# A change to a kernel

A Trainium2 kernel in Tile. Each change is traced through the code before it is run; then its result is given, and at the end why.

## The inputs

From the reference program:

~~~python
kernel_name = 'mk_perceiver_d1_seqx_r2_31ae89'
~~~

The reference program's inputs, by name, type and shape:

~~~text
x: float32 [16, 128, 512]
ctx_1024: float32 [16, 2048, 512]
L0_attn_Wq_down: float32 [512, 1024]
L0_attn_Wk_down: float32 [512, 1024]
L0_attn_Wv_down: float32 [512, 1024]
L0_attn_Wq_up_c: float32 [64, 16]
L0_attn_Wq_up_e: float32 [64, 16]
L0_attn_Wk_up_c: float32 [64, 16]
L0_attn_Wk_up_e: float32 [64, 16]
L0_attn_Wv_up: float32 [64, 32]
L0_attn_Wc: float32 [512, 512]
L0_ffn_Wr: float32 [8, 512]
L0_ffn_A: float32 [8, 64, 512]
L0_ffn_Bw: float32 [8, 512, 64]
~~~

## The kernel

This version passes the check below.

~~~python
import math
from contextlib import ExitStack
import numpy as np
import concourse.bass as bass
import concourse.tile as tile
from concourse import bacc, mybir
from concourse._compat import with_exitstack
from concourse.bass_utils import run_bass_kernel_spmd
F32 = mybir.dt.float32
F32R = mybir.dt.float32r
AF = mybir.ActivationFunctionType
ALU = mybir.AluOpType
AX = mybir.AxisListType
PSUM = bass.MemoryType.PSUM
DRAM = bass.MemoryType.DRAM
P = 128
B, S, V, D = 16, 128, 2048, 512
H, L, DH = 16, 64, 32
DE = DH // 2
E, R = 8, 64
KC = D // P
VC = V // 512
HC = H // 4
GB = 4
EPS = 1e-5
SCALE = 1.0 / math.sqrt(DH)
NEG = -1e30
C_ID, C_MASK, C_COS, C_SIN, C_RANK = 0, 128, 256, 272, 288
C_N = 296
POOL_T = (3, 7)
POOL_N = (3, 7)
AHEAD = 2
def constants():
    c = np.zeros((P, C_N), np.float32)
    c[:, C_ID : C_ID + P] = np.eye(P)
    c[:, C_MASK : C_MASK + P] = np.where(np.tril(np.ones((S, S), bool)), 0.0, NEG)
    inv = (1.0 / np.float32(10000.0) ** (np.arange(0, DE, 2, dtype=np.float32) / DE)).astype(np.float32)
    freqs = np.arange(S, dtype=np.float32)[:, None] * inv[None, :]
    emb = np.concatenate((freqs, freqs), axis=-1)
    c[:, C_COS : C_COS + DE] = np.cos(emb)
    c[:, C_SIN : C_SIN + DE] = np.sin(emb) * np.tile(np.array([-1.0, 1.0], np.float32), DE // 2)
    c[:, C_RANK : C_RANK + E] = np.arange(E, 0, -1)
    return c
class Split:
    def __init__(self, hi, lo):
        self.hi, self.lo = hi, lo
    def __getitem__(self, at):
        return Split(self.hi[at], self.lo[at])
    def flat(self, pattern):
        return Split(self.hi.rearrange(pattern), self.lo.rearrange(pattern))
@with_exitstack
def perceiver_block(ctx: ExitStack, tc: tile.TileContext, io: dict, out: bass.AP):
    nc = tc.nc
    const = ctx.enter_context(tc.tile_pool(name="const", bufs=1))
    sb = ctx.enter_context(tc.tile_pool(name="sb", bufs=1))
    ps = ctx.enter_context(tc.tile_pool(name="ps", bufs=1, space=PSUM))
    dram = ctx.enter_context(tc.tile_pool(name="dram", bufs=1, space=DRAM))
    BUFS = {
        "stage": 4, "ctx_hi": 5, "ctx_lo": 5, "sc": 2,
        "pT_hi": 2, "pT_lo": 2, "x": 2, "h": 1, "h1": 1, "hT_hi": 1, "hT_lo": 1, "hT1_hi": 1, "hT1_lo": 1, "x1": 3, "f2k": 2, "vv": 2,
        "qk": 1, "qT_hi": 1, "qT_lo": 1, "att": 3, "aT": 2,
    }
    def new(tag, shape, name, dt=F32):
        return sb.tile(shape, dt, tag=tag, name=name, bufs=BUFS.get(tag, 2))
    PBUFS = {
        "sc": 2, "trB": 1, "av": 1, "tr": 2, "acc": 2}
    def bank(tag, name):
        return ps.tile([P, 512], F32, tag=tag, name=name, bufs=PBUFS[tag])
    def new_split(tag, shape, name):
        return Split(
            new(f"{tag}_hi", shape, f"{name}_hi", F32R), new(f"{tag}_lo", shape, f"{name}_lo", F32R)
        )
    def split(dst, src, low=None):
        nc.scalar.copy(dst.hi, src)
        (low or nc.vector).tensor_tensor(dst.lo, src, dst.hi.bitcast(F32), ALU.subtract)
    def product(acc, a, b, start, stop):
        nc.tensor.matmul(acc, a.hi, b.hi, start=start, stop=False)
        nc.tensor.matmul(acc, a.hi, b.lo, start=False, stop=False)
        nc.tensor.matmul(acc, a.lo, b.hi, start=False, stop=stop)
    cst = const.tile([P, C_N], F32, name="cst")
    nc.sync.dma_start(cst, io["consts"])
    ident = cst[:, C_ID : C_ID + P]
    mask = cst[:, C_MASK : C_MASK + S]
    mhalf = const.tile([P, 1], F32, name="mhalf")
    nc.gpsimd.memset(mhalf, -0.5)
    kb = Split(
        const.tile([P, HC, 4, S], F32R, name="kb_hi"), const.tile([P, HC, 4, S], F32R, name="kb_lo")
    )
    nc.gpsimd.memset(kb.hi.bitcast(F32), 0.0)
    nc.gpsimd.memset(kb.lo.bitcast(F32), 0.0)
    spill = dram.tile([B, S, D], F32, name="spill")
    rest_of = dram.tile([B, S, D], F32, name="rest_of")
    w_r = const.tile([P, KC, E], F32, name="w_r")
    nc.gpsimd.dma_start(w_r, io["WrT"].rearrange("(c p) n -> p c n", p=P))
    def small(n, tag, name, parts=P):
        return new(tag, [parts, n], name)
    def layernorm(src, name, tag="h"):
        stats = small(6, "stats", f"st_{name}")
        nc.vector.bn_stats(stats, src)
        mv = small(2, "mv", f"mv_{name}")
        nc.vector.bn_aggr(mv, stats)
        rstd = small(1, "rstd", f"rs_{name}")
        nc.gpsimd.tensor_scalar_add(rstd, mv[:, 1:2], EPS)
        nc.gpsimd.tensor_tensor(rstd, rstd, mhalf, ALU.pow)
        h = new(tag, [P, D], f"h_{name}")
        nc.vector.tensor_scalar(h, src, mv[:, 0:1], rstd, ALU.subtract, ALU.mult)
        return h
    def turned(src, name, at=0, tag="tr"):
        tr = bank(tag, f"tr_{name}")
        for c in range(4):
            nc.tensor.transpose(
                tr[:, c * P : (c + 1) * P], src[:, at + c * P : at + (c + 1) * P], ident
            )
        return tr
    def blocks(tr):
        return tr.rearrange("p (c t) -> p c t", c=4)
    w = {}
    def load_weights():
        for n in "qkvc":
            w[n] = Split(
                const.tile([P, KC, D], F32R, name=f"w_{n}_hi", tag=f"w_{n}_hi", bufs=1),
                const.tile([P, KC, D], F32R, name=f"w_{n}_lo", tag=f"w_{n}_lo", bufs=1),
            ) if n != "c" else None
        ups = {}
        for n in "qkv":
            up = ups[n] = const.tile([P, 2 * DH], F32, name=f"up_{n}")
            nc.gpsimd.memset(up, 0.0)
            for j in range(2):
                rows, at = slice(j * L, (j + 1) * L), j * DH
                if n == "v":
                    nc.gpsimd.dma_start(up[rows, at : at + DH], io["Wv_up"])
                else:
                    nc.gpsimd.dma_start(up[rows, at : at + DE], io[f"W{n}_up_c"])
                    nc.gpsimd.dma_start(up[rows, at + DE : at + DH], io[f"W{n}_up_e"])
        for n in "qkv":
            down = []
            for g, part in enumerate(("hi", "lo")):
                t = const.tile([P, 4, D], F32, tag=f"w_c_{part}", name=f"down_{n}_{g}", bufs=1)
                nc.sync.dma_start(
                    t, io[f"W{n}_downT"][g * 512 : (g + 1) * 512].rearrange("(a p) c -> p a c", p=P)
                )
                down.append(t)
            yield
            for c in range(KC):
                fold = bank("acc", f"fold_{n}_{c}")
                for pair in range(H // 2):
                    nc.tensor.matmul(
                        fold[:, pair * 2 * DH : (pair + 1) * 2 * DH],
                        down[pair // 4][:, pair % 4, c * P : (c + 1) * P],
                        ups[n],
                        start=True,
                        stop=True,
                    )
                split(w[n][:, c, :], fold)
                yield
        w["c"] = Split(
            const.tile([P, KC, D], F32R, name="w_c_hi", tag="w_c_hi", bufs=1),
            const.tile([P, KC, D], F32R, name="w_c_lo", tag="w_c_lo", bufs=1),
        )
        for i in range(2):
            t = new("stage", [P, 2, D], f"wc_{i}")
            nc.sync.dma_start(t, io["Wc"].rearrange("(c p) n -> p c n", p=P)[:, 2 * i : 2 * i + 2])
            split(w["c"][:, 2 * i : 2 * i + 2, :], t)
        yield
    class Stream:
        def __init__(self, tag, source, pool_parts):
            self.tag, self.source, self.pool_parts = tag, source, pool_parts
            self.ready, self.n = {}, 0
        def get(self, k):
            while self.n < min(k + 1 + AHEAD, 2 * VC * B):
                i = self.n
                t = new("stage", [P, 2, 512], f"{self.tag}_st_{i}")
                nc.sync.dma_start(t, self.source(*divmod(i, 2 * VC)))
                s = new_split("ctx", [P, 2, 512], f"{self.tag}_{i}")
                split(s, t, nc.gpsimd if i % (2 * VC) in self.pool_parts else None)
                self.ready[i] = s
                self.n += 1
            return self.ready.pop(k)
    def source_T(b, i):
        v, half = divmod(i, 2)
        return io["ctxT"][b, half * 256 : (half + 1) * 256, v * 512 : (v + 1) * 512].rearrange(
            "(c p) n -> p c n", p=P
        )
    def source_N(b, i):
        return io["ctx"][b, i * 256 : (i + 1) * 256].rearrange("(j p) d -> p j d", p=P)
    stream_T = Stream("ctxT", source_T, POOL_T)
    stream_N = Stream("ctx", source_N, POOL_N)
    state, tokens, heads = {}, {}, {}
    def scores(b):
        x = new("x", [P, D], f"x_{b}")
        nc.sync.dma_start(x, io["x"][b])
        h = layernorm(x, f"1_{b}", "h1")
        yield
        hT = new_split("hT1", [P, KC, S], f"hT1_{b}")
        split(hT, blocks(turned(h, f"1_{b}", 0, "trB")))
        yield
        sc = []
        mx = small(VC, "mx", f"mx_{b}")
        for v in range(VC):
            acc = bank("sc", f"psc_{b}_{v}")
            if v % 2 == 0:
                sc.append(new("sc", [P, 1024], f"sc_{b}_{v}"))
            for half in range(2):
                ct = stream_T.get((b * VC + v) * 2 + half)
                for j in range(2):
                    c = 2 * half + j
                    product(acc, hT[:, c, :], ct[:, j, :], c == 0, c == KC - 1)
                if half == 1:
                    nc.vector.tensor_scalar(
                        sc[-1][:, v % 2 * 512 : (v % 2 + 1) * 512], acc, 1.0, None, ALU.mult, ALU.max,
                        accum_out=mx[:, v : v + 1],
                    )
                yield
        nm = small(1, "nm", f"nm_{b}")
        nc.vector.tensor_reduce(nm, mx, AX.X, ALU.max, negate=True)
        parts = small(2, "parts", f"parts_{b}")
        for i in range(2):
            nc.scalar.activation(sc[i], sc[i], AF.Exp, bias=nm, accum_out=parts[:, i : i + 1])
        den = small(1, "den", f"den_{b}")
        nc.gpsimd.tensor_tensor(den, parts[:, :1], parts[:, 1:], ALU.add)
        rden = small(1, "rden", f"rden_{b}")
        nc.vector.reciprocal(rden, den)
        state[b] = (sc, rden)
        yield
    def gather(b):
        sc, rden = state.pop(b)
        def turn(v):
            pT = new_split("pT", [P, 4, P], f"pT_{b}_{v}")
            split(pT, blocks(turned(sc[v // 2], f"p_{b}_{v}", v % 2 * 512, "trB")))
            return pT
        acc = bank("av", f"av_{b}")
        ahead = turn(0)
        yield
        for v in range(VC):
            now = ahead
            if v == VC - 1:
                x = new("x", [P, D], f"xx_{b}")
                nc.sync.dma_start(x, io["x"][b])
            for half in range(2):
                ct = stream_N.get((b * VC + v) * 2 + half)
                for j in range(2):
                    n = 2 * half + j
                    product(
                        acc, now[:, n, :], ct[:, j, :],
                        v == 0 and n == 0, v == VC - 1 and n == 3,
                    )
                if half == 0 and v + 1 < VC:
                    ahead = turn(v + 1)
                yield
        x1 = new("x1", [P, D], f"x1_{b}")
        nc.vector.scalar_tensor_tensor(x1, acc, rden, x, ALU.mult, ALU.add)
        tokens[b] = x1
        yield
    def project(b):
        x1 = tokens.pop(b)
        h = layernorm(x1, f"2_{b}")
        hT = new_split("hT", [P, KC, S], f"hT2_{b}")
        yield
        split(hT, blocks(turned(h, f"2_{b}")))
        yield
        qk = new("qk", [P, 2, D], f"qk_{b}")
        vv = new("vv", [P, D], f"vv_{b}")
        for i, n in enumerate("qkv"):
            acc = bank("acc", f"{n}_{b}")
            for c in range(KC):
                product(acc, hT[:, c, :], w[n][:, c, :], c == 0, c == KC - 1)
                if c == 1:
                    yield
            nc.scalar.copy(vv if n == "v" else qk[:, i, :], acc)
            if n == "k":
                e = qk.rearrange("p i (h f) -> p (i h) f", f=DH)[:, :, DE:]
                rot = new("f2k", [P, 2 * H, DE], f"rot_{b}")
                for odd in range(2):
                    nc.gpsimd.tensor_tensor(
                        rot[:, :, odd::2],
                        e[:, :, 1 - odd :: 2],
                        cst[:, None, C_SIN + odd : C_SIN + DE : 2].to_broadcast([P, 2 * H, DE // 2]),
                        ALU.mult,
                    )
                nc.vector.tensor_tensor(
                    e, e, cst[:, None, C_COS : C_COS + DE].to_broadcast([P, 2 * H, DE]), ALU.mult
                )
                nc.vector.tensor_tensor(e, e, rot, ALU.add)
            yield
        qT = new_split("qT", [P, HC, S], f"qT_{b}")
        split(qT, blocks(turned(qk[:, 0, :], f"q_{b}")))
        kT = blocks(turned(qk[:, 1, :], f"k_{b}"))
        for j in range(4):
            rows = slice(j * DH, (j + 1) * DH)
            split(kb[rows, :, j, :], kT[rows])
        heads[b] = (x1, qT, vv)
        yield
    def attend(b):
        x1, qT, vv = heads.pop(b)
        nmx = small(H, "nmx", f"nmx_{b}")
        sm = small(H, "sm", f"sm_{b}")
        rsm = small(H, "rsm", f"rsm_{b}")
        atts = []
        for c in range(HC):
            acc = bank("acc", f"pss_{b}_{c}")
            product(acc, qT[:, c, :], kb[:, c].flat("p h t -> p (h t)"), True, True)
            att = new("att", [P, 4, S], f"att_{b}_{c}")
            hs = slice(4 * c, 4 * c + 4)
            for i in range(4):
                nc.vector.tensor_tensor_reduce(
                    att[:, i, :], acc[:, i * S : (i + 1) * S], mask, 1.0, -3e38, ALU.add, ALU.max,
                    accum_out=nmx[:, 4 * c + i : 4 * c + i + 1],
                )
            nc.vector.tensor_scalar_mul(nmx[:, hs], nmx[:, hs], -SCALE)
            for i in range(4):
                at = 4 * c + i
                nc.scalar.activation(
                    att[:, i, :], att[:, i, :], AF.Exp,
                    bias=nmx[:, at : at + 1], scale=SCALE, accum_out=sm[:, at : at + 1],
                )
            nc.vector.reciprocal(rsm[:, hs], sm[:, hs])
            nc.gpsimd.tensor_tensor(
                att, att, rsm[:, hs, None].to_broadcast([P, 4, S]), ALU.mult
            )
            atts.append(att)
            yield
        acc = bank("acc", f"y_{b}")
        for c in range(HC):
            aT = new("aT", [P, 4, S], f"aT_{b}_{c}")
            nc.scalar.copy(
                aT, blocks(turned(atts[c].rearrange("p h t -> p (h t)"), f"a_{b}_{c}"))
            )
            for j in range(4):
                at = c * P + j * DH
                nc.tensor.matmul(
                    acc[j * DH : (j + 1) * DH, c * P : (c + 1) * P],
                    vv[:, at : at + DH], aT[:, j, :], start=True, stop=True,
                )
            yield
        yT = new_split("hT", [P, HC, S], f"yT_{b}")
        split(yT, blocks(acc))
        acc = bank("acc", f"o_{b}")
        yield
        for c in range(HC):
            product(acc, yT[:, c, :], w["c"][:, c, :], c == 0, c == HC - 1)
        x2 = new("f2k", [P, D], f"x2_{b}")
        nc.vector.tensor_tensor(x2, acc, x1, ALU.add)
        nc.gpsimd.dma_start(spill[b], x2)
        yield
    def load_experts():
        for n, key in (("a", "AT"), ("b", "BT")):
            w[n] = []
            for i in range(2):
                t = new("stage", [P, 2, D], f"w{n}_{i}")
                nc.sync.dma_start(t, io[key].rearrange("(c p) n -> p c n", p=P)[:, 2 * i : 2 * i + 2])
                s = new_split("ctx", [P, 2, D], f"w_{n}_{i}")
                split(s, t)
                w[n].append(s)
        yield
    def prepare(b0):
        shape = [P, KC, GB, S]
        n = "kq"[b0 // GB % 2]
        hT = Split(
            const.tile(shape, F32R, tag=f"w_{n}_hi", name=f"hT3_hi_{b0}", bufs=1),
            const.tile(shape, F32R, tag=f"w_{n}_lo", name=f"hT3_lo_{b0}", bufs=1),
        )
        first = small(KC * GB, "first", f"first_{b0}")
        for g in range(GB):
            x2 = new("x", [P, D], f"x3_{b0}_{g}")
            nc.sync.dma_start(x2, spill[b0 + g])
            h = layernorm(x2, f"3_{b0}_{g}", "h1")
            r = new("hT1_hi", [P, D], f"res_{b0}_{g}")
            nc.gpsimd.tensor_tensor(r, x2, h, ALU.add)
            nc.sync.dma_start(rest_of[b0 + g], r)
            split(hT[:, :, g, :], blocks(turned(h, f"3_{b0}_{g}", 0, "trB")))
            yield
        first = first.rearrange("p (c g) -> p c g", c=KC)
        nc.gpsimd.tensor_tensor(
            first, hT.hi[:, :, :, 0].bitcast(F32), hT.lo[:, :, :, 0].bitcast(F32), ALU.add
        )
        lg = bank("av", f"lg_{b0}")
        for c in range(KC):
            nc.tensor.matmul(
                lg[:GB, :E], first[:, c, :], w_r[:, c, :], start=(c == 0), stop=(c == KC - 1)
            )
        def tiny(n, tag):
            return sb.tile([GB, n], F32, tag=f"g_{tag}", name=f"g_{tag}_{b0}", bufs=1)
        rank = cst[:GB, C_RANK : C_RANK + E]
        z = tiny(E, "z")
        nc.vector.tensor_copy(z, lg[:GB, :E])
        top, best = [], []
        for n in range(2):
            m, key, k, one = tiny(1, f"m{n}"), tiny(E, f"key{n}"), tiny(1, f"k{n}"), tiny(E, f"one{n}")
            nc.vector.tensor_reduce(m, z, AX.X, ALU.max)
            nc.vector.scalar_tensor_tensor(key, z, m, rank, ALU.is_equal, ALU.mult)
            nc.vector.tensor_reduce(k, key, AX.X, ALU.max)
            nc.vector.tensor_scalar(one, rank, k, None, ALU.is_equal)
            top.append(m)
            best.append(one)
            if n == 0:
                rest = tiny(E, "rest")
                nc.vector.scalar_tensor_tensor(rest, one, -3e38, z, ALU.mult, ALU.add)
                z = rest
        nm, ex, dn = tiny(1, "nm"), tiny(1, "ex"), tiny(1, "dn")
        nc.vector.tensor_scalar_mul(nm, top[0], -1.0)
        nc.scalar.activation(ex, top[1], AF.Exp, bias=nm)
        nc.vector.tensor_scalar_add(dn, ex, 1.0)
        nc.vector.reciprocal(dn, dn)
        gate = tiny(E, "gate")
        nc.vector.scalar_tensor_tensor(gate, best[1], ex, best[0], ALU.mult, ALU.add)
        wide = new("hT1_lo", [GB, E, R], f"wide_{b0}")
        nc.vector.tensor_scalar(wide, gate[:, :, None].to_broadcast([GB, E, R]), dn, None, ALU.mult)
        yield
        gp = bank("av", f"gp_{b0}")
        for m in range(KC):
            nc.tensor.matmul(
                gp[:, m * GB : (m + 1) * GB],
                wide.rearrange("b e r -> b (e r)")[:, m * P : (m + 1) * P],
                ident[:GB, :GB],
                start=True,
                stop=True,
            )
        gT = small(KC * GB, "gT", f"gT_{b0}")
        nc.vector.tensor_copy(gT, gp[:, : KC * GB])
        group[b0] = (hT, gT)
        yield
    def experts(b0):
        hT, gT = group.pop(b0)
        mid = []
        for m in range(KC):
            if m % 2 == 0:
                pair = Split(
                    new("stage", [P, 2, GB, S], f"mid_hi_{b0}_{m}", F32R),
                    new("stage", [P, 2, GB, S], f"mid_lo_{b0}_{m}", F32R),
                )
            acc = bank("sc", f"mid_{b0}_{m}")
            for c in range(KC):
                product(
                    acc,
                    w["a"][c // 2][:, c % 2, m * P : (m + 1) * P],
                    hT[:, c].flat("p g t -> p (g t)"),
                    c == 0,
                    c == KC - 1,
                )
            gated = new("pT_lo", [P, GB, S], f"gated_{b0}_{m}")
            nc.vector.tensor_tensor(
                gated,
                acc.rearrange("p (g t) -> p g t", g=GB),
                gT[:, m * GB : (m + 1) * GB, None].to_broadcast([P, GB, S]),
                ALU.mult,
            )
            split(pair[:, m % 2], gated)
            mid.append(pair[:, m % 2])
            yield
        for g in range(GB):
            acc = bank("sc", f"ffn_{b0}_{g}")
            for m in range(KC):
                product(acc, mid[m][:, g, :], w["b"][m // 2][:, m % 2, :], m == 0, m == KC - 1)
            res = new("pT_hi", [P, D], f"back_{b0}_{g}")
            nc.sync.dma_start(res, rest_of[b0 + g])
            o = new("vv", [P, D], f"out_{b0}_{g}")
            nc.vector.tensor_tensor(o, acc, res, ALU.add)
            nc.gpsimd.dma_start(out[b0 + g], o)
            yield
    def run(jobs):
        steps = []
        for n, (g, count, start, end) in enumerate(jobs):
            steps += [(start + (k + 0.5) / count * (end - start), n, g) for k in range(count)]
            steps.append((end, n, g))
        for _, _, g in sorted(steps, key=lambda s: s[:2]):
            next(g, None)
        for g, *_ in jobs:
            for _ in g:
                raise AssertionError("a job has more steps than it said")
    group = {}
    folding = load_weights()
    jobs = [(folding, 16, 0.0, 1.6)]
    for b in range(B):
        jobs += [
            (scores(b), 11, b - 0.25, b + 1.0),
            (gather(b), 10, b + 1.1, b + 2.15),
            (project(b), 9, b + 2.25, b + 3.0),
            (attend(b), 10, b + 3.1, b + 4.0),
        ]
    t = B + 1.2
    jobs.append((load_experts(), 1, t, t))
    for n in range(B // GB):
        jobs.append((prepare(n * GB), 7, t, t + 0.4))
        t = max(t + 0.4, B + 1.5)
        jobs.append((experts(n * GB), 9, t, t + 0.5))
        t += 0.1 if n + 2 < B // GB else 1.0
    run(jobs)
def kernel(**inputs):
    def laid(a):
        return np.ascontiguousarray(a)
    p = {k.removeprefix("L0_attn_").removeprefix("L0_ffn_"): np.asarray(v) for k, v in inputs.items()}
    arrays = {
        "x": laid(p["x"]),
        "ctx": laid(p["ctx_1024"]),
        "ctxT": laid(p["ctx_1024"].transpose(0, 2, 1)),
        "Wq_downT": laid(p["Wq_down"].T),
        "Wk_downT": laid(p["Wk_down"].T),
        "Wv_downT": laid(p["Wv_down"].T),
        "Wq_up_c": laid(p["Wq_up_c"]),
        "Wq_up_e": laid(p["Wq_up_e"]),
        "Wk_up_c": laid(p["Wk_up_c"]),
        "Wk_up_e": laid(p["Wk_up_e"]),
        "Wv_up": laid(p["Wv_up"]),
        "Wc": laid(p["Wc"]),
        "WrT": laid(p["Wr"].T),
        "AT": laid(p["A"].reshape(E * R, D).T),
        "BT": laid(p["Bw"].transpose(0, 2, 1).reshape(E * R, D)),
        "consts": constants(),
    }
    nc = bacc.Bacc("TRN2", target_bir_lowering=False, num_devices=1)
    io = {
        n: nc.dram_tensor(f"in_{n}_dram", a.shape, F32, kind="ExternalInput").ap()
        for n, a in arrays.items()
    }
    out = nc.dram_tensor("out_0_dram", (B, S, D), F32, kind="ExternalOutput").ap()
    with tile.TileContext(nc, schedule_with_timeline_sim=True) as tc:
        perceiver_block(tc, io, out)
    r = run_bass_kernel_spmd(nc, [{f"in_{n}_dram": a for n, a in arrays.items()}], core_ids=[0])
    return r.results[0]["out_0_dram"]
~~~

## The check

Each version is built for the chip and then run in the instruction-level simulator with its race detector on. The run must end, and the outputs must be finite and agree with the reference within bounds. A version can fail by a data race, a semaphore race, a deadlock, NaN or inf, wrong values, a read of memory that it has not written, or a refusal by the build. The simulator fills memory that was never written with NaN and refuses most reads of bytes that still belong to an earlier tile. Tile gives a tile its slot at its first write; tiles of one tag take their slots in the order in which the code first writes them, while other ready work may be reordered; a deadlock over slots is found when the kernel is built.

## Change 1, to the kernel above

~~~diff
--- before.py
+++ after.py
@@ -56,6 +56,7 @@
     ps = ctx.enter_context(tc.tile_pool(name="ps", bufs=1, space=PSUM))
     dram = ctx.enter_context(tc.tile_pool(name="dram", bufs=1, space=DRAM))
     BUFS = {
+        "yT_hi": 1, "yT_lo": 1,
         "stage": 4, "ctx_hi": 5, "ctx_lo": 5, "sc": 2,
         "pT_hi": 2, "pT_lo": 2, "x": 2, "h": 1, "h1": 1, "hT_hi": 1, "hT_lo": 1, "hT1_hi": 1, "hT1_lo": 1, "x1": 3, "f2k": 2, "vv": 2,
         "qk": 1, "qT_hi": 1, "qT_lo": 1, "att": 3, "aT": 2,
@@ -63,6 +64,7 @@
     def new(tag, shape, name, dt=F32):
         return sb.tile(shape, dt, tag=tag, name=name, bufs=BUFS.get(tag, 2))
     PBUFS = {
+        "yT_hi": 1, "yT_lo": 1,
         "sc": 2, "trB": 1, "av": 1, "tr": 2, "acc": 2}
     def bank(tag, name):
         return ps.tile([P, 512], F32, tag=tag, name=name, bufs=PBUFS[tag])
@@ -86,12 +88,9 @@
     kb = Split(
         const.tile([P, HC, 4, S], F32R, name="kb_hi"), const.tile([P, HC, 4, S], F32R, name="kb_lo")
     )
-    nc.gpsimd.memset(kb.hi.bitcast(F32), 0.0)
-    nc.gpsimd.memset(kb.lo.bitcast(F32), 0.0)
     spill = dram.tile([B, S, D], F32, name="spill")
     rest_of = dram.tile([B, S, D], F32, name="rest_of")
     w_r = const.tile([P, KC, E], F32, name="w_r")
-    nc.gpsimd.dma_start(w_r, io["WrT"].rearrange("(c p) n -> p c n", p=P))
     def small(n, tag, name, parts=P):
         return new(tag, [parts, n], name)
     def layernorm(src, name, tag="h"):
@@ -116,6 +115,8 @@
         return tr.rearrange("p (c t) -> p c t", c=4)
     w = {}
     def load_weights():
+        nc.gpsimd.memset(kb.hi.bitcast(F32), 0.0)
+        nc.gpsimd.memset(kb.lo.bitcast(F32), 0.0)
         for n in "qkvc":
             w[n] = Split(
                 const.tile([P, KC, D], F32R, name=f"w_{n}_hi", tag=f"w_{n}_hi", bufs=1),
@@ -128,10 +129,10 @@
             for j in range(2):
                 rows, at = slice(j * L, (j + 1) * L), j * DH
                 if n == "v":
-                    nc.gpsimd.dma_start(up[rows, at : at + DH], io["Wv_up"])
+                    nc.sync.dma_start(up[rows, at : at + DH], io["Wv_up"])
                 else:
-                    nc.gpsimd.dma_start(up[rows, at : at + DE], io[f"W{n}_up_c"])
-                    nc.gpsimd.dma_start(up[rows, at + DE : at + DH], io[f"W{n}_up_e"])
+                    nc.sync.dma_start(up[rows, at : at + DE], io[f"W{n}_up_c"])
+                    nc.sync.dma_start(up[rows, at + DE : at + DH], io[f"W{n}_up_e"])
         for n in "qkv":
             down = []
             for g, part in enumerate(("hi", "lo")):
@@ -332,7 +333,7 @@
                     vv[:, at : at + DH], aT[:, j, :], start=True, stop=True,
                 )
             yield
-        yT = new_split("hT", [P, HC, S], f"yT_{b}")
+        yT = new_split("yT", [P, HC, S], f"yT_{b}")
         split(yT, blocks(acc))
         acc = bank("acc", f"o_{b}")
         yield
@@ -343,6 +344,7 @@
         nc.gpsimd.dma_start(spill[b], x2)
         yield
     def load_experts():
+        nc.sync.dma_start(w_r, io["WrT"].rearrange("(c p) n -> p c n", p=P))
         for n, key in (("a", "AT"), ("b", "BT")):
             w[n] = []
             for i in range(2):
@@ -353,12 +355,18 @@
                 w[n].append(s)
         yield
     def prepare(b0):
-        shape = [P, KC, GB, S]
-        n = "kq"[b0 // GB % 2]
-        hT = Split(
-            const.tile(shape, F32R, tag=f"w_{n}_hi", name=f"hT3_hi_{b0}", bufs=1),
-            const.tile(shape, F32R, tag=f"w_{n}_lo", name=f"hT3_lo_{b0}", bufs=1),
-        )
+        shape = [P, 2, GB, S]
+        hT = []
+        for i in range(2):
+            if b0 // GB % 2:
+                hi, lo = (
+                    const.tile(shape, F32R, tag=f"w_{'qk'[i]}_{n}", name=f"hT3_{n}_{b0}_{i}", bufs=1)
+                    for n in ("hi", "lo")
+                )
+            else:
+                hi = new("sc", shape, f"hT3_hi_{b0}_{i}", F32R)
+                lo = new(("sc", "ctx_lo")[i], shape, f"hT3_lo_{b0}_{i}", F32R)
+            hT.append(Split(hi, lo))
         first = small(KC * GB, "first", f"first_{b0}")
         for g in range(GB):
             x2 = new("x", [P, D], f"x3_{b0}_{g}")
@@ -367,12 +375,18 @@
             r = new("hT1_hi", [P, D], f"res_{b0}_{g}")
             nc.gpsimd.tensor_tensor(r, x2, h, ALU.add)
             nc.sync.dma_start(rest_of[b0 + g], r)
-            split(hT[:, :, g, :], blocks(turned(h, f"3_{b0}_{g}", 0, "trB")))
+            tr = blocks(turned(h, f"3_{b0}_{g}", 0, "trB"))
+            for i in range(2):
+                split(hT[i][:, :, g, :], tr[:, 2 * i : 2 * i + 2])
             yield
         first = first.rearrange("p (c g) -> p c g", c=KC)
-        nc.gpsimd.tensor_tensor(
-            first, hT.hi[:, :, :, 0].bitcast(F32), hT.lo[:, :, :, 0].bitcast(F32), ALU.add
-        )
+        for i in range(2):
+            nc.gpsimd.tensor_tensor(
+                first[:, 2 * i : 2 * i + 2],
+                hT[i].hi[:, :, :, 0].bitcast(F32),
+                hT[i].lo[:, :, :, 0].bitcast(F32),
+                ALU.add,
+            )
         lg = bank("av", f"lg_{b0}")
         for c in range(KC):
             nc.tensor.matmul(
@@ -433,7 +447,7 @@
                 product(
                     acc,
                     w["a"][c // 2][:, c % 2, m * P : (m + 1) * P],
-                    hT[:, c].flat("p g t -> p (g t)"),
+                    hT[c // 2][:, c % 2].flat("p g t -> p (g t)"),
                     c == 0,
                     c == KC - 1,
                 )
@@ -469,21 +483,26 @@
                 raise AssertionError("a job has more steps than it said")
     group = {}
     folding = load_weights()
-    jobs = [(folding, 16, 0.0, 1.6)]
+    jobs = [(folding, 16, -0.1, 0.9)]
+    first = [
+        ((-0.6, 0.5), (0.5, 1.1), (1.1, 1.6), (1.6, 2.2)),
+        ((0.6, 1.5), (1.5, 2.2), (2.25, 2.9), (2.9, 3.6)),
+        ((1.4, 2.4), (2.5, 3.4), (3.5, 4.2), (4.25, 5.0)),
+    ]
     for b in range(B):
-        jobs += [
-            (scores(b), 11, b - 0.25, b + 1.0),
-            (gather(b), 10, b + 1.1, b + 2.15),
-            (project(b), 9, b + 2.25, b + 3.0),
-            (attend(b), 10, b + 3.1, b + 4.0),
-        ]
-    t = B + 1.2
-    jobs.append((load_experts(), 1, t, t))
-    for n in range(B // GB):
-        jobs.append((prepare(n * GB), 7, t, t + 0.4))
-        t = max(t + 0.4, B + 1.5)
-        jobs.append((experts(n * GB), 9, t, t + 0.5))
-        t += 0.1 if n + 2 < B // GB else 1.0
+        o = b - 0.6
+        times = ((o - 0.25, o + 1.0), (o + 1.1, o + 2.15), (o + 2.25, o + 3.0), (o + 3.1, o + 4.0))
+        if b < len(first):
+            times = first[b]
+        for job, count, when in zip((scores, gather, project, attend), (11, 10, 9, 10), times):
+            jobs.append((job(b), count, *when))
+    t = B - 0.6
+    jobs.append((load_experts(), 1, t + 0.9, t + 0.9))
+    for n, (p0, p1, e0, e1) in enumerate(
+        ((0.95, 1.2, 1.2, 1.7), (1.3, 1.7, 1.7, 2.3), (1.8, 2.3, 2.3, 2.9), (3.05, 3.3, 3.3, 3.9))
+    ):
+        jobs.append((prepare(n * GB), 7, t + p0, t + p1))
+        jobs.append((experts(n * GB), 9, t + e0, t + e1))
     run(jobs)
 def kernel(**inputs):
     def laid(a):
~~~

### Trace

1. Hunks in order.
- `BUFS` gains `yT_hi`, `yT_lo`, one slot each. `PBUFS` gains the same keys, used by no `bank` call.
- The `kb` memsets move into `load_weights`. The `w_r` load moves to `load_experts`, on sync.
- The `up` loads move from gpsimd to sync.
- `attend` takes `yT` from its own tag instead of `hT`.
- `prepare` splits `hT` into two pieces of `[P, 2, GB, S]`. Odd groups take tags `w_q_*` and `w_k_*`. Even groups take `sc` and `ctx_lo`.
- The split, `first` and the `experts` operand follow that shape.
- The schedule gets new times, with a table for the first three batches.

2. Space. All figures are bytes per partition, padded to 32.
- const: `cst` 1184, `mhalf` 32, `kb` 16384, `w_r` 128, the eight `w_*` 65536, three `up` 768. The sum is 84032.
- sb: `stage` 16384, `ctx_hi` and `ctx_lo` 40960, `sc` 8192, `pT` 8192, `x` 4096, `h` and `h1` 4096, `hT` 4096, `hT1` 4096, `x1` 6144, `f2k` 4096, `vv` 4096, `qk` 4096, `qT` 4096, `att` 6144, `aT` 4096, `yT` 4096. The sum is 126976.
- Small tags: eight of 32 by 2 (512), and `nmx`, `sm`, `rsm`, `first`, `gT` of 64 by 2 (640). Fourteen `g_` tiles make 448. The sum is 1600.
- The total is 212608. The Trainium skill's SBUF page gives about 208 KiB usable, which is 212992. It fits with about 200 bytes to spare.
- The new piece is 2·4·128·4 = 4096 bytes, equal to the `sc` and `ctx_lo` slots and below the 8192 of `w_q_*`. No tag grows.

3. Are `kb` and `w_r` written before their first read? `folding` starts at -0.1, with its first step near -0.07, and the memsets run in that step. `kb` is then written by `split(kb[rows, :, j, :], ...)` in `project(0)`, from 1.1 on, and read in `attend(0)` from 1.6. `w_r` is read in `prepare(0)`, which starts at t + 0.95, and `load_experts` runs at t + 0.9. Both writes come first in the code.

4. Are the folded weights complete before use? `folding` ends at 0.9 and `project(0)` starts at 1.1, so `w["q"]`, `w["k"]`, `w["v"]` exist. `w["c"]` is remade in the last folding step and read in `attend(0)`. The `up` loads follow a gpsimd memset of the same tile. Tile tracks that write-after-write, whichever queue issues the load, so nothing is left open.

5. Job order for the first batches. `gather(0)` starts at 0.5, when `scores(0)` ends. The end step of `scores(0)` has time 0.5, and the first step of `gather(0)` comes later, so `state[0]` is set. `project(0)` starts at 1.1 and `attend(0)` at 1.6, each after its supplier's end. Batch 1 chains 1.5, 2.2, 2.25, 2.9. Batch 2 chains 2.4, 2.5, 3.4, 3.5, 4.2, 4.25. Batch 3 has o = 2.4, so its scores start at 2.15 and its gather at 3.5. No `pop` misses.

6. Does the early `load_experts` starve the streams? Here t = 15.4, so it runs at 16.3. `gather(15)` spans 15.5 to 16.55 in ten steps. Step 7 is at 16.2875 and takes chunk 126. Chunk 127 was already requested by the look-ahead and holds one slot. Four expert tiles then hold four of five `ctx_hi` and `ctx_lo` slots for the rest of the kernel, since `w["a"]` and `w["b"]` are read by every `experts`. After chunk 127 is consumed, one `ctx_lo` slot and one `ctx_hi` slot remain.

7. The even-group `hT`. The lines are:
`hi = new("sc", shape, f"hT3_hi_{b0}_{i}", F32R)`
`lo = new(("sc", "ctx_lo")[i], shape, f"hT3_lo_{b0}_{i}", F32R)`
By hand for b0 = 0:
- i = 0: hi is tag `sc`, lo is tag `sc`.
- i = 1: hi is tag `sc`, lo is tag `ctx_lo`.
That makes three `sc` tiles. `BUFS` says `"sc": 2`. Are all three live at once?

8. First writes for g = 0 run in the loop `for i in range(2): split(hT[i][:, :, g, :], ...)`. The order is hi0, lo0, hi1, lo1. Once `scores(15)`'s two tiles are released by `gather(15)`, hi0 and lo0 take both `sc` slots. hi1 then needs hi0 or lo0 to be released.

9. When is hi0 released? After its last access. Its accessors are the splits for g = 0 to 3, the `first` add with `i = 0`, and `product(acc, ..., hT[c // 2][:, c % 2]..., c == 0, c == KC - 1)` in `experts(0)` for c = 0, 1 and every m up to 3. lo0 has the same accessors.

10. Can those accessors finish without hi1? The m = 0 accumulation reads hT[1] for c = 2 and 3, and closes with `stop` at c = 3. Its result is evacuated into `gated`. The PSUM tag `sc` has two banks, so m = 2 needs m = 0's bank back, which needs its c = 2, 3 products, which read hi1. The m = 3 reads of hi0 therefore wait on hi1's data. Independently, `gT`, needed to evacuate m = 0, comes through `lg` from `first`, whose second half reads hi1. So hi1's first write waits for hi0's release, and that release waits for work that needs hi1. This is a cycle, and reordering ready work does not open it. hi0 is never given up before `experts(0)`.

11. Remaining places. Odd groups: the generator uses tags `w_q_hi`, `w_q_lo`, `w_k_hi`, `w_k_lo`, one slot and one tile each, free after the last `project`. b0 = 12 follows `experts(4)` in the code. The `yT` tag is written and consumed once per `attend`, with no conflict. In the `first` add, `first[:, 2i:2i+2]` is [P, 2, 4], matching `hi[:, :, :, 0]`, and it is all in SBUF on gpsimd, which is legal. The split reads `tr[:, 2i:2i+2]`, of shape [P, 2, 128], matching the destination.

12. Weighing. The space total fits narrowly, and the moved writes precede their reads. The one fault found is certain on every schedule: three simultaneously live `sc` tiles on two slots in `prepare(0)`. It is a slot deadlock, expected when the kernel is built, before any value is computed.

Verdict before the run: it deadlocks (chance of passing: 4 in 100).

### Result

The version deadlocked.

~~~text
DeadlockException: Deadlock detected!
Tile hT3_hi_0_1_7823 (needed by I-7847, InstTensorCopy from kernel.py::76) is waiting for a slot of tag 'sc' of pool 'sb' (bufs=2); all of that tag's slots are held by hT3_hi_0_0_7821, hT3_lo_0_0_7822.
Tile tr_3_0_1_7869 (needed by I-7870, InstMatmult from kernel.py::110) is waiting for a slot of tag 'trB' of pool 'ps' (bufs=1); all of that tag's slots are held by tr_3_0_0_7840.
Tile x3_4_0_8074 (needed by I-8075, InstDMACopy from kernel.py::373) is waiting for a slot of tag 'x' of pool 'sb' (bufs=2); all of that tag's slots are held by x3_0_2_7878, x3_0_3_7901.
Tile h_3_0_2_7887 (needed by I-7888, InstTensorScalarPtr from kernel.py::105) is waiting for a slot of tag 'h1' of pool 'sb' (bufs=1); all of that tag's slots are held by h_3_0_1_7864.
Tile mv_2_15_8044 (needed by I-8045, InstBNStatsAggregate from kernel.py::100) is waiting for a slot of tag 'mv' of pool 'sb' (bufs=2); all of that tag's slots are held by mv_3_0_2_7882, mv_3_0_3_7905.
Tile att_14_3_8167 (needed by I-8168, InstCustomDveAnt from kernel.py::306) is waiting for a slot of tag 'att' of pool 'sb' (bufs=3); all of that tag's slots are held by att_14_0_7971, att_14_1_8013, att_14_2_8057.
If the tiles on a line above must be live at the same time, raise bufs= for their tag or give some of them another tag.
  line 535, in kernel: with tile.TileContext(nc, schedule_with_timeline_sim=True) as tc:
~~~

## Trying a fix

Steps 7 to 10 found this fault: `hT3_hi_0_1` waits for tag `sc` (bufs=2), held by `hT3_hi_0_0` and `hT3_lo_0_0`. A repair must supply one more 4096-byte slot; step 6 leaves one in `ctx_hi`, and raising `sc` would overrun SBUF.

~~~diff
--- before.py
+++ after.py
@@ -365,5 +365,5 @@
                 )
             else:
-                hi = new("sc", shape, f"hT3_hi_{b0}_{i}", F32R)
+                hi = new(("sc", "ctx_hi")[i], shape, f"hT3_hi_{b0}_{i}", F32R)
                 lo = new(("sc", "ctx_lo")[i], shape, f"hT3_lo_{b0}_{i}", F32R)
             hT.append(Split(hi, lo))
~~~

The four even-group tiles now take two `sc` slots and the fifth slots of `ctx_hi` and `ctx_lo`, so all can be live together at no extra space. The `ctx_hi` tile must wait for chunk 127, which `gather(15)` consumes without needing `prepare(0)`. The remaining risk is a hidden cycle where `prepare(4)` takes `w_q_*` and `w_k_*` while `project(15)` still reads them; its reads need none of the `trB` or `h1` slots held meanwhile, so none is expected. Chance of passing: 88 in 100.

The patched version passed the check.

The run confirms that one changed tag closes the deadlock, and that the overlap of `prepare(4)` with `project(15)` hides no second one. It cures the fault, gives up no part of the change and adds no byte; piece 1 of an even group now also waits for a `ctx_hi` slot, as it already did for `ctx_lo`. No other hunk was tested alone, and the patched version was not run on a chip.

## Why change 1 failed

The rule that decides the case is that tiles which must be live together need a slot each under their tag. It comes from the way Tile gives slots, at first write and against `bufs`, and the build reports the breach. Before the change, the high and the low part of `hT` were one tile each, on separate `w_k_*` or `w_q_*` tags, so no part waited for another.

On a chip. The build stops while the instructions are being ordered, so no program exists and nothing reaches a chip.

The trace in hindsight. The verdict before the run was right. Steps 7 to 10 decided it and hold. The space sum of step 2 recounts to 84032 + 126976 + 1600 = 212608 bytes, and the chunk numbers of step 6 hold.

Step 10 closed the cycle through `experts(0)` and `first`. The message shows a nearer link that the trace left out: `tr_3_0_1` waits for `trB`, held by `tr_3_0_0`, whose half for piece 1 has no tile to be split into. The splits of piece 0 for g = 1 to 3 are stuck behind that bank.

Step 6 counted one free `ctx_hi` and one free `ctx_lo` slot. The patched version uses both, and no second fault appeared.

To carry over. When a tile is split into pieces that borrow slots of existing tags, count for each tag the pieces live at once, after all index choices are expanded, against `bufs`. Follow the first-write order to see whether any holder can be released before the last piece gets its slot.
